# A change to a kernel

A Trainium2 kernel in raw Bass. Each change is traced through the code before it is run; then its result is given, and at the end why.

## The inputs

The reference program's inputs, by name, type and shape:

~~~text
L0_attn_x: float32 [4, 512, 512]
L0_attn_wq_a: float32 [128, 512]
L0_attn_q_a_ln_w: float32 [128]
L0_attn_wq_b: float32 [4096, 128]
L0_attn_wkv_a: float32 [96, 512]
L0_attn_kv_a_ln_w: float32 [32]
L0_attn_wkv_b: float32 [6144, 32]
L0_attn_wo: float32 [512, 4096]
L0_ffn_w_gate: float32 [1376, 512]
L0_ffn_w_up: float32 [1376, 512]
L0_ffn_w_down: float32 [512, 1376]
L0_c: float32 [4, 512]
L0_wmod: float32 [512, 3072]
~~~

## The kernel

This version passes the check below. Parts that the changes do not touch are left out, as marked.

~~~python
from contextlib import ExitStack
import concourse.bass as bass
from concourse import mybir
F32 = mybir.dt.float32
F32R = mybir.dt.float32r
I32 = mybir.dt.int32
BF16 = mybir.dt.bfloat16
ALU = mybir.AluOpType
ACT = mybir.ActivationFunctionType
AX = mybir.AxisListType
P = 128
B, S, D = 4, 512, 512
H, NOPE, ROPE, VD, KVR, QR = 32, 64, 64, 128, 32, 128
HALF = ROPE // 2
I = 1376
TC = S // P
KC = D // P
IC = (I + P - 1) // P
HG = 4
G = H // HG
QD = KVR + ROPE
QW = HG * QD
QA = QR + KVR + ROPE
TRI = P * TC * (TC + 1) // 2
ONE = 1
NEG = -3.0e38
EPS_LN, EPS_RMS, EPS_BIT = 1e-5, 1e-6, 1e-5
MSCALE = 0.1 * 4.852030263919617 + 1.0
SCALE = (NOPE + ROPE) ** -0.5 * MSCALE * MSCALE
SC_ORDER = [3, 2, 0, 1]
# ... lines 31 to 39 stand in the diff
    top = [(nc.sbuf_base + 31) // 32 * 32]
    def place(name, shape, dt=F32, at=None):
        size = 2 if dt is BF16 else 4
        for n in shape[1:]:
            size *= n
        off = top[0] if at is None else at
        t = nc.alloc_sbuf_tensor_at(name, list(shape), dt, offset=off)
        end = (off + size + 31) // 32 * 32
        assert end <= nc.sbuf_usable_end, name
        if at is None:
            top[0] = end
        return t, end
    ident, _ = place("ident", (P, P))
    ones, _ = place("ones", (P, P))
    mask, _ = place("mask", (P, S))
    cos_sb, _ = place("cos_sb", (P, TC, HALF))
    sin_sb, _ = place("sin_sb", (P, TC, 2, HALF))
    junk, e = place("junk", (P, IC * D // 4 // 2), at=top[0])
    below, _ = place("below", (P, 2, KC * I // 4), at=e)
    g_sb, _ = place("g_sb", (P, G, D))
    wq_sb, _ = place("wq_sb", (P, G * QW))
# ... lines 61 to 63 left out
    gate_raw, _ = place("gate_raw", (P, KC, I), at=top[0])
    gate_w, _ = place("gate_w", (P, KC, I), F32R)
    up_raw, _ = place("up_raw", (P, KC, I), at=top[0])
    up_w, _ = place("up_w", (P, KC, I), F32R)
    down_raw, _ = place("down_raw", (P, IC, D), at=top[0])
    down_w, _ = place("down_w", (P, IC, D), F32R)
    bit, _ = place("bit", (P, 32))
    mod_all, _ = place("mod_all", (P, 4, KC, B))
    x_sb, _ = place("x_sb", (P, TC, D))
    wqn_t, _ = place("wqn_t", (NOPE, H, QR), at=top[0])
    ut_sb, _ = place("ut_sb", (P, TC, 2 * D))
    wkn_t, _ = place("wkn_t", (NOPE, H, KVR), at=top[0])
    ga_sb, _ = place("ga_sb", (P, D))
    gb_sb, _ = place("gb_sb", (P, D))
    mod_a, _ = place("mod_a", (P, 2, KC))
    mod_c, _ = place("mod_c", (P, 2, KC))
    qnT, _ = place("qnT", (P, S))
    kt_sb, _ = place("kt_sb", (P, TC, QD))
    k_hi, _ = place("k_hi", (P, S), F32R)
    k_lo, _ = place("k_lo", (P, S), F32R)
    small_a, _ = place("small_a", (P, 96))
    small_c, _ = place("small_c", (P, 96))
    shared = top[0]
    q_hi, e = place("q_hi", (P, 2, S), F32R, at=shared)
    q_lo, e = place("q_lo", (P, 2, S), F32R, at=e)
    rot, e = place("rot", (P, 2, 2, 2, HG, HALF), at=e)
    rb, e = place("rb", (P, 2, TC, HG, KVR), at=e)
    pr, e = place("pr", (P, 2, TRI), at=e)
    pts, e = place("pts", (P, HG, TRI), at=e)
    rsb, e = place("rsb", (P, S), at=e)
    qs, e = place("qs", (P, 2, TC, HG, QD), at=e)
# ... lines 95 to 101 stand in the diff
    stage, _ = place("stage", (P, 2, KC, 2 * D), at=e)
    h2_hi, e = place("h2_hi", (P, KC, S), F32R, at=e)
    h2_lo, e = place("h2_lo", (P, KC, S), F32R, at=e)
    gcopy, e = place("gcopy", (P, 2, S), at=e)
    inter, e = place("inter", (P, 2, S), at=e)
    i_hi, e = place("i_hi", (P, 2, S), F32R, at=e)
    i_lo, e = place("i_lo", (P, 2, S), F32R, at=e)
    qa_sb, e = place("qa_sb", (P, TC, QA), at=e)
    qtok, e = place("qtok", (P, TC, QR), at=e)
    scr, e = place("scr", (P, TC, QR), at=e)
    krot, e = place("krot", (P, 2, TC, 2, HALF), at=e)
    mrow, _ = place("mrow", (B, 6, D), at=e)
    c_t, ce_t, cs_t = small_c[:, 0:16], small_c[:, 16:32], small_c[:, 32:48]
    ctx = ExitStack()
    ps = ctx.enter_context(nc.psum_tensor("ps", [P, 8, 512], F32))
# ... lines 117 to 137 left out
    g_done = sem("g_done")
    below_done = sem("below_done")
    tern_done = sem("tern_done")
    su_sum = sem("su_sum")
    su_sumps = sem("su_sumps")
    su_bit = sem("su_bit")
    su_tern = sem("su_tern")
# ... lines 145 to 159 left out
    xc_done = sem("xc_done")
# ... lines 161 to 172 left out
    qg_abs = sem("qg_abs")
    qg_rot = sem("qg_rot")
    qs_done = sem("qs_done")
    q_tr = sem("q_tr")
    qh_done = sem("qh_done")
    ql_done = sem("ql_done")
    s_done = sem("s_done")
    s_red = sem("s_red")
# ... lines 181 to 184 left out
    pts_dve = sem("pts_dve")
    rs_done = sem("rs_done")
    rb_done = sem("rb_done")
    av_done = sem("av_done")
    r_done = sem("r_done")
    rsb_done = sem("rsb_done")
    ut_done = sem("ut_done")
# ... lines 192 to 195 left out
    up_ps = sem("up_ps")
    gc_done = sem("gc_done")
    in_done = sem("in_done")
    ihi_done = sem("ihi_done")
    ilo_done = sem("ilo_done")
    dn_used = sem("dn_used")
    dn_done = sem("dn_done")
    from_one = [x2_done, y_done, yp_done, y_out, s_done, av_done, pts_act, pts_dve, rsb_done, qg_abs, qg_rot, qh_done,
                ql_done, s_red, ut_done, q_tr, in_done, gw_used, g_done, below_done, tern_done]
    def alone(eng):
# ... lines 206 to 212 stand in the diff
        link(dve.tensor_scalar(t.bitcast(I32), a.bitcast(I32), 1, None, ALU.logical_shift_right))
        linked()
        link(dve.tensor_scalar(y.bitcast(I32), t.bitcast(I32), -1.0, float(0x5f3759df), ALU.mult, ALU.add))
        linked()
        for _ in range(3):
            link(dve.tensor_tensor(t, y, y, ALU.mult))
            linked()
            link(dve.scalar_tensor_tensor(t, t, -0.5, a, ALU.mult, ALU.mult))
            linked()
            link(dve.scalar_tensor_tensor(y, t, 1.5, y, ALU.add, ALU.mult))
            linked()
    def linker(eng, chain, base):
        n = [0]
        def link(ins):
            n[0] += 1
            ins.then_inc(chain, 1)
        def linked():
            eng.wait_ge(chain, base + n[0])
        return n, link, linked
    def pe_rows(pe, bb, half, pair):
        pe.wait_ge(xa_done, (bb + 1) * TC)
        for k in range(2 * half, 2 * half + 2):
            for t in range(TC):
                m = pe.transpose(ps[:, pair + k % 2, t * P:(t + 1) * P], xn_a[:, t, k * P:(k + 1) * P], ident[:])
# ... lines 237 to 244 left out
    def pe_latents_t(pe, bb, pair):
        pe.wait_ge(tok_done, (bb + 1) * 2)
        for t in range(TC):
            m = pe.transpose(ps[:, pair, t * P:(t + 1) * P], qtok[:, t, :], ident[:])
        m.then_inc(lat_tr, 1)
        for t in range(TC):
            m = pe.transpose(ps[0:QD, pair + 1, t * P:(t + 1) * P], kt_sb[:, t, :], ident[:])
# ... lines 252 to 259 left out
    def act_latents(act, bb, pair):
        act.wait_ge(qa_ps, bb + 1)
        act.activation(qa_sb[:].rearrange("p (a t) n -> p a t n", a=2),
                       ps[:, pair:pair + 2, :].rearrange("p a (t n) -> p a t n", t=2)[:, :, :, 0:QA],
                       ACT.Copy).then_inc(qa_done, 1)
    def act_latents_t(act, bb, pair):
        act.wait_ge(lat_tr, bb * 2 + 1)
        act.activation(qnT[:], ps[:, pair, :], ACT.Copy, scale=qln_sb[:, 0:1]).then_inc(qnT_done, 1)
        act.wait_ge(lat_tr, bb * 2 + 2)
        act.activation(k_hi[0:QD, :], ps[0:QD, pair + 1, :], ACT.Copy).then_inc(kh_done, 1)
    def dve_projections(dve, bb):
        n, link, linked = linker(dve, chain_a, bb * N_CHAIN_A)
# ... lines 272 to 274 left out
        def statistics():
            dve.wait_ge(x_in, (bb + 1) * 16)
            for t in range(TC):
                link(dve.bn_stats(small_a[:, 6 * t:6 * t + 6], x_sb[:, t, :]))
        def root():
            linked()
            alone(dve)
            for t in range(TC):
                link(dve.bn_aggr(small_a[:, 24 + 2 * t:26 + 2 * t], small_a[:, 6 * t:6 * t + 6]))
            linked()
            rsqrt(dve, link, linked, small_a[:, 32:36], mv[:, :, 1], small_a[:, 64:68], small_a[:, 72:76], EPS_LN)
        def rows():
            for t in range(TC):
                dve.tensor_scalar(xn_a[:, t, :], x_sb[:, t, :], small_a[:, 24 + 2 * t:25 + 2 * t],
                                  small_a[:, 32 + t:33 + t], ALU.subtract, ALU.mult).then_inc(xa_done, 1)
        def norms():
            dve.wait_ge(qa_done, bb + 1)
            for t in range(TC):
                link(dve.tensor_tensor_reduce(scr[:, t, :], qa_sb[:, t, 0:QR], qa_sb[:, t, 0:QR], 1.0 / QR, 0.0,
                                              ALU.mult, ALU.add, small_a[:, 40 + t:41 + t]))
# ... lines 295 to 315 left out
    def dve_key_low(dve, bb, pair):
        dve.wait_ge(kh_done, bb + 1)
        dve.tensor_tensor(k_lo[0:QD, :], ps[0:QD, pair + 1, :], k_hi[0:QD, :].bitcast(F32),
                          ALU.subtract).then_inc(kl_done, 1)
    with nc.Block() as block:
        @block.sync
        def _(sp):
# ... lines 323 to 331 left out
            sp.dma_start(gate_raw[:], wg.rearrange("(k p) n -> p k n", p=P)).then_inc(su_w[0], 16)
# ... lines 333 to 339 left out
            sp.dma_start(up_raw[:], wu.rearrange("(k p) n -> p k n", p=P)).then_inc(su_w[1], 16)
            sp.dma_start(wq_sb[:].rearrange("p (g a n) -> p g a n", g=G, a=3)[:, :, 1:3, :], wqp).then_inc(su_wqp, 16)
            sp.wait_ge(su_pad, 1)
            sp.dma_start(down_raw[:, 0:IC - 1, :],
                         wd[0:(IC - 1) * P, :].rearrange("(k p) n -> p k n", p=P)).then_inc(su_w[2], 16)
            sp.dma_start(down_raw[0:rows_of(IC - 1), IC - 1, :], wd[(IC - 1) * P:, :]).then_inc(su_w[2], 16)
# ... lines 346 to 350 left out
            sp.dma_start(ga_sb[:], mod_dram[0, 2 * D:3 * D].partition_broadcast(P)).then_inc(ga_in, 16)
            sp.dma_start(gb_sb[:], mod_dram[0, 5 * D:6 * D].partition_broadcast(P)).then_inc(gb_in, 16)
        @block.gpsimd
        def _(pool):
            pool.memset(ident[:], 0.0).then_inc(su_id, 1)
            pool.memset(ones[:], 1.0).then_inc(su_id, 1)
            pool.memset(mask[:], 0.0).then_inc(su_id, 1)
            pool.memset(down_raw[:, IC - 1, :], 0.0).then_inc(su_pad, 1)
# ... lines 359 to 361 left out
            pool.affine_select(out=mask[:], in_=mask[:], compare_op=ALU.is_ge, fill=NEG, base=S - P,
                               pattern=[[-1, S]], channel_multiplier=1).then_inc(su_id, 1)
        @block.scalar
        def _(act):
            act.wait_ge(su_c, 16)
            act.activation(ce_t, c_t, ACT.Exp, scale=-1.0).then_inc(su_exp, 1)
            def sums(n, raw, need):
# ... lines 369 to 371 left out
                for i in range(4):
                    if 4 * n + i >= 1:
                        act.wait_ge(su_sum, 4 * n + i)
                    act.activation(junk[:].bitcast(BF16)[:, 0:q], flat[:, i * q:(i + 1) * q], ACT.Abs,
                                   accum_out=bit[:, 4 * n + i:4 * n + i + 1]).then_inc(su_sum, 1)
            def queries(i):
                act.wait_ge(su_wqps, i + 1)
                act.activation(wq_sb[:].rearrange("p (g a n) -> p g a n", g=G, a=3)[:, 4 * i:4 * i + 4, 0, :],
                               ps[:, 3 - i, :].rearrange("p (g n) -> p g n", g=4), ACT.Copy).then_inc(su_wqsb, 1)
            sums(0, gate_raw, 16)
# ... lines 382 to 385 left out
            sums(1, up_raw, 16)
            act.wait_ge(su_const, 64)
            act_latents_t(act, 0, 6)
            sums(2, down_raw, 32)
            queries(1)
        @block.tensor
        def _(pe):
            def modulation(i):
                pe.wait_ge(su_stage[i % 2], 16 * (i // 2 + 1))
                for n in range(2):
                    if 2 * i + n >= 2:
                        pe.wait_ge(su_modsb, 2 * i + n - 1)
                    for k in range(KC):
                        m = pe.matmul(ps[0:B, n, :], cs_t[:, k * B:(k + 1) * B], stage[:, i % 2, k, n * D:(n + 1) * D],
                                      start=(k == 0), stop=(k == KC - 1))
                    m.then_inc(su_modps, 1)
            def weight_sum(n):
                pe.wait_ge(su_sum, 4 * n + 4)
                pe.matmul(ps[:, 0, n * 4:n * 4 + 4], ones[:], bit[:, 4 * n:4 * n + 4], start=True,
# ... lines 405 to 413 left out
            for n, a in enumerate((0, 1, 3, 4)):
                for k in range(KC):
                    i = (n * KC + k) * B
                    m = pe.transpose(ps[:, 2, i:i + B], mrow[:, a, k * P:(k + 1) * P], ident[0:B, 0:B])
            m.then_inc(su_mt, 1)
            def queries(i):
                for h in range(i * H // 4, (i + 1) * H // 4):
# ... lines 421 to 434 left out
            for n in (1, 2):
                pe.wait_ge(su_bit, 5 * n - 4)
                weight_sum(n)
        @block.vector
        def _(dve):
# ... lines 440 to 444 left out
            dve.tensor_tensor(cs_t, cs_t, c_t, ALU.mult).then_inc(su_silu, 1)
# ... lines 446 to 448 left out
            def thresholds(n):
                dve.wait_ge(su_sumps, n + 1)
                dve.tensor_reduce(bit[:, 12 + n:13 + n], ps[:, 0, n * 4:n * 4 + 4], AX.X, ALU.add).then_inc(su_bit, 1)
                dve.wait_ge(su_bit, n * 5 + 1)
                dve.tensor_scalar(bit[:, 15 + n:16 + n], bit[:, 12 + n:13 + n], 1.0 / (I * D), None,
                                  ALU.mult).then_inc(su_bit, 1)
                dve.wait_ge(su_bit, n * 5 + 2)
                dve.tensor_scalar(bit[:, 18 + n:19 + n], bit[:, 15 + n:16 + n], EPS_BIT, 0.5, ALU.add,
                                  ALU.mult).then_inc(su_bit, 1)
                if n == 0:
                    dve.tensor_copy(bit[:, 24:25], bit[:, 15:16]).then_inc(su_bit, 1)
                else:
                    dve.tensor_tensor(bit[:, 24 + n:25 + n], bit[:, 23 + n:24 + n], bit[:, 15 + n:16 + n],
# ... lines 462 to 477 stand in the diff
            root()
            rows()
            for i in range(6):
                modulation(i)
            dve.wait_ge(su_mt, 1)
            dve.tensor_copy(mod_all[:].rearrange("p a k b -> p (a k b)"), ps[:, 2, 0:4 * KC * B]).then_inc(su_modall, 1)
            dve.wait_ge(su_modall, 1)
            scales = mod_all[:].rearrange("p (e f) k b -> p e f (k b)", f=2)[:, :, 1, :]
            dve.tensor_scalar(scales, scales, 1.0, None, ALU.add).then_inc(su_modall, 1)
            dve.wait_ge(su_modall, 2)
            shifts()
            gates = mrow[:].rearrange("b (e f) n -> b e f n", e=2)[:, :, 2, :]
            size = mrow[:].rearrange("b (e f) n -> b e f n", e=2)[:, :, 0, :]
            dve.scalar_tensor_tensor(size, gates, -1.0, gates, ALU.mult, ALU.max).then_inc(su_gate, 1)
            dve.wait_ge(su_gate, 1)
            dve.tensor_scalar(gates, gates, 0.0, 2.0, ALU.is_ge, ALU.mult).then_inc(su_gate, 1)
            dve.wait_ge(su_gate, 2)
            dve.tensor_scalar(gates, gates, -1.0, None, ALU.add).then_inc(su_gate, 1)
            dve.wait_ge(su_gate, 3)
# ... lines 497 to 511 stand in the diff
        eng.tensor_tensor(h2_lo[:, :, cols], h2[:, :, cols], h2_hi[:, :, cols].bitcast(F32),
                          ALU.subtract).then_inc(h2lo_done, 1)
    def steps(eng, b, step):
        with eng.Fori(0, H // 8 - 1) as it:
            for j in range(8):
                step(b * H + it * 8, b * G + it * 2, it * 2, j, False)
        it = H // 8 - 1
        for j in range(8):
            step(b * H + it * 8, b * G + it * 2, it * 2, j, True)
# ... lines 521 to 525 left out
    START = [("Q", 0), ("Q", 1), ("Q", 2), ("X", 0), ("Q", 3), ("S", 0)]
    def ffn_order(with_next):
        if not with_next:
            return [("F", ic) for ic in range(IC)]
        return [("F", 0), ("F", 1), ("F", 2), ("F", 3), ("R", 0), ("R", 1), ("F", 4), ("L", 0), ("F", 5), ("F", 6),
                ("F", 7), ("T", 0), ("F", 8), ("Q", 0), ("Q", 1), ("F", 9), ("X", 0), ("Q", 2), ("F", 10), ("Q", 3),
                ("S", 0)]
    def parts_of(i):
        return range(2 * i, min(2 * i + 2, 7))
    with nc.Block() as block:
        @block.sync
        def _(sp):
            def batch(b, with_next, first):
                if first:
                    with sp.Fori(0, G) as g:
                        sp.wait_ge(gw_used, ONE + g)
                        alone(sp)
                        sp.dma_start(wo_g[:], wo[:, bass.ds(g * HG, HG), :]).then_inc(gw_in, 16)
                        sp.dma_start(wv_g[:], wv[:, bass.ds(g * HG, HG), :]).then_inc(gw_in, 16)
                if with_next:
# ... lines 546 to 548 left out
                    sp.dma_start(ga_sb[:], mod_dram[b + 1, 2 * D:3 * D].partition_broadcast(P)).then_inc(ga_in, 16)
                for t in range(TC):
                    sp.wait_ge(y_done, ONE + b * TC + t + 1)
                    alone(sp)
                    sp.dma_start(out_v[b, :, t, :], ut_sb[:, t, 0:D]).then_inc(y_out, 16)
                if with_next:
                    sp.dma_start(gb_sb[:], mod_dram[b + 1, 5 * D:6 * D].partition_broadcast(P)).then_inc(gb_in, 16)
# ... lines 556 to 558 left out
        def _(pool):
            def rotate(pb, p, G_par, tc, first):
                pool.wait_ge(qg_rot, ONE + (pb + p + 1) * 2)
                if not first:
# ... lines 563 to 567 left out
            def batch(b, with_next, first):
                def step(ub, gb, gl, j, last):
                    pool.wait_ge(rs_done, ub + j + 1)
                    alone(pool)
                    pool.tensor_copy(rb[:, j // 4, :, j % 4, :],
                                     stat[:, 32 + 4 * (j % 4):36 + 4 * (j % 4)].unsqueeze(2).broadcast_to((P, TC, KVR))
                                     ).then_inc(rb_done, 1)
                    p = j + 7
                    if not (last and p >= 8):
# ... lines 577 to 580 left out
                if with_next:
                    for p in range(7):
                        rotate((b + 1) * H, p, p // 4, p % 4, p < 4)
                for t in range(TC):
                    pool.wait_ge(yp_done, ONE + b * TC + t + 1)
                    pool.tensor_tensor(ut_sb[:, t, 0:D], ut_sb[:, t, D:2 * D], ut_sb[:, t, 0:D],
# ... lines 587 to 591 left out
        def _(act):
            def q_abs(ub, p, first, bank=7):
                act.wait_ge(qg_rot, ONE + (ub + p + 1) * 2)
                if not first:
                    act.wait_ge(q_tr, ONE + ub + 4 * (p // 4 - 1))
                act.activation(qs[:, (p // 4) % 2, p % 4, :, 0:KVR],
                               ps[:, bank, 0:HG * KVR].rearrange("p (h c) -> p h c", h=HG), ACT.Copy).then_inc(qg_abs, 1)
            def q_high(ub, v, bank=5):
# ... lines 600 to 602 left out
                act.activation(q_hi[0:QD, v % 2, :], ps[0:QD, bank, :], ACT.Copy).then_inc(qh_done, 1)
            def exps(ub, x_):
                act.wait_ge(negm, ub + x_ + 1)
                for i, qc in enumerate(SC_ORDER):
                    n = (qc + 1) * P
                    pp = pr[:, x_ % 2, P_OFF[qc]:P_OFF[qc] + n]
                    m = act.activation(pp, pp, ACT.Exp, bias=stat[:, 8 + 4 * (x_ % 2) + qc:9 + 4 * (x_ % 2) + qc],
                                       scale=SCALE, accum_out=stat[:, 16 + 4 * (x_ % 4) + qc:17 + 4 * (x_ % 4) + qc])
                m.then_inc(p_done, 1)
            def batch(b, with_next, first):
                exps(b * H, 0)
                q_high(b * H, 2)
                def step(ub, gb, gl, j, last):
                    g = j // 4
                    if not (last and j + 1 >= 8):
# ... lines 618 to 634 stand in the diff
                act.wait_ge(modc_done, b + 1)
                for t in range(TC):
                    act.wait_ge(trc_done, b * TC + t + 1)
                    cols = slice(t * P, (t + 1) * P)
                    for k in range(KC):
                        m = act.activation(h2[:, k, cols], ps[:, ROW_BANK[t], k * P:(k + 1) * P], ACT.Identity,
                                           bias=mod_c[:, 0, k:k + 1], scale=mod_c[:, 1, k:k + 1])
                    m.then_inc(h2_done, 1)
                    act.wait_ge(h2_done, b * TC + t + 1)
                    act.activation(h2_hi[:, :, cols], h2[:, :, cols], ACT.Copy).then_inc(h2hi_done, 1)
                for n, (kind, ic) in enumerate(ffn_order(with_next)):
# ... lines 646 to 650 left out
                    act.wait_ge(gate_ps, b * IC + ic + 1)
                    if ic >= 2:
                        act.wait_ge(in_done, ONE + b * IC + ic - 1)
                    act.activation(gcopy[0:M, ic % 2, :], ps[0:M, pair, :], ACT.Copy).then_inc(gc_done, 1)
                    act.wait_ge(in_done, ONE + b * IC + ic + 1)
                    if ic >= 2:
                        act.wait_ge(dn_used, b * (IC - 1) + ic - 1)
                    act.activation(i_hi[0:M, ic % 2, :], inter[0:M, ic % 2, :], ACT.Copy).then_inc(ihi_done, 1)
            def piece(bb, kind, i, pair):
# ... lines 660 to 665 left out
                elif kind == "Q":
                    for p in parts_of(i):
                        q_abs(bb * H, p, p < 4, pair + p % 2)
                elif kind == "X":
                    for v in range(2):
                        q_high(bb * H, v, pair + v)
# ... lines 672 to 675 left out
        def _(pe):
            def q_gen(ub, p, gl, bank=None):
                if bank is None:
                    bank = 7
                    pe.wait_ge(qg_abs, ONE + ub + p)
                    pe.wait_ge(qg_rot, ONE + (ub + p) * 2)
                tc = p % 4
                w = wq_sb[:, bass.ds((gl + p // 4) * QW, QW)]
                pe.matmul(ps[:, bank, 0:QW], qnT[:, tc * P:(tc + 1) * P], w, start=True,
                          stop=True).then_inc(qg_done, 1)
            def q_transpose(ub, v, bank=None):
                pe.wait_ge(qs_done, (ub + 4 * (v // 4) + 4) * 2)
                pe.wait_ge(qg_abs, ONE + ub + 4 * (v // 4) + 4)
                if bank is None:
                    bank = 5
                    pe.wait_ge(qh_done, ONE + ub + v)
                    pe.wait_ge(ql_done, ONE + ub + v)
                for tc in range(TC):
                    m = pe.transpose(ps[0:QD, bank, tc * P:(tc + 1) * P], qs[:, (v // 4) % 2, tc, v % 4, :], ident[:])
                m.then_inc(q_tr, 1)
            def scores(ub, w, chunks, base=0, again=True):
                if 3 in chunks:
                    pe.wait_ge(qh_done, ONE + ub + w + 1)
                    pe.wait_ge(ql_done, ONE + ub + w + 1)
                    if base == 0:
                        pe.wait_ge(s_red, ONE + (ub + w) * 4)
                elif again:
                    pe.wait_ge(s_red, ONE + (ub + w) * 4 + 1)
                for qc in chunks:
                    bank, off = SC_BANK[qc]
                    n = (qc + 1) * P
                    o = ps[:, base + bank, off:off + n]
                    q = slice(qc * P, (qc + 1) * P)
# ... lines 709 to 711 left out
            def piece(bb, kind, i, pair):
# ... lines 713 to 718 left out
                elif kind == "Q":
                    if i == 0:
                        pe.wait_ge(qnT_done, bb + 1)
                    for p in parts_of(i):
                        q_gen(bb * H, p, 0, pair + p % 2)
                elif kind == "X":
                    for v in range(2):
                        q_transpose(bb * H, v, pair + v)
                elif kind == "S":
                    pe.wait_ge(kh_done, bb + 1)
                    pe.wait_ge(kl_done, bb + 1)
                    scores(bb * H, 0, SC_ORDER[:3], pair)
            def free(bb, kind, i):
                if kind == "F":
                    pe.wait_ge(in_done, ONE + (bb - 1) * IC + i + 1)
# ... lines 734 to 740 left out
                elif kind == "Q":
                    pe.wait_ge(qg_abs, ONE + bb * H + parts_of(i)[-1] + 1)
                elif kind == "X":
                    pe.wait_ge(qh_done, ONE + bb * H + 2)
                    pe.wait_ge(ql_done, ONE + bb * H + 2)
            def batch(b, with_next, first):
                scores(b * H, 0, SC_ORDER[3:], 4)
                pe.wait_ge(in_done, ONE + b * IC)
                pe.wait_ge(qg_abs, ONE + b * H + 7)
                scores(b * H, 1, SC_ORDER[:3], 6)
                pe.wait_ge(s_red, ONE + (b * H + 1) * 4)
                q_transpose(b * H, 2)
                if not first:
                    pe.wait_ge(yp_done, ONE + (b - 1) * TC + 1)
                scores(b * H, 1, SC_ORDER[3:], 0, False)
                pe.wait_ge(yp_done, ONE + b * TC)
# ... lines 757 to 763 stand in the diff
                def step(ub, gb, gl, j, last):
                    g = j // 4
                    pe.wait_ge(p_done, ub + j + 1)
                    pe.wait_ge(pts_act, ONE + ub + j)
                    pe.wait_ge(pts_dve, ONE + ub + j)
                    for kc in range(TC):
                        for qc in range(kc, TC):
                            off = T_OFF[kc] + (qc - kc) * P
                            m = pe.transpose(ps[:, 2 + off // 512, off % 512:off % 512 + P],
                                             pr[:, j % 2, P_OFF[qc] + kc * P:P_OFF[qc] + (kc + 1) * P], ident[:])
                    m.then_inc(pt_done, 1)
                    if not (last and j + 7 >= 8):
                        if j == 0:
                            pe.wait_ge(s_red, ONE + (ub + 2) * 4)
# ... lines 778 to 783 stand in the diff
                        pe.wait_ge(gw_in, (gb + g + 1) * 32)
                        pe.wait_ge(ut_done, ONE + gb + g)
                        for h in range(HG):
# ... lines 787 to 810 stand in the diff
                        pe.wait_ge(rsb_done, ONE + gb + g + 1)
                        for kc in range(TC):
                            for h in range(HG):
                                m = pe.matmul(ps[h * KVR:(h + 1) * KVR, 6, kc * P:], kt_sb[:, kc, 0:KVR],
                                              pts[:, h, T_OFF[kc]:T_OFF[kc] + S - kc * P],
                                              start=(kc == 0), stop=(kc == TC - 1))
                        m.then_inc(av_done, 1)
                steps(pe, b, step)
                def rows_t(t):
                    pe.wait_ge(xc_done, b * TC + t + 1)
# ... lines 821 to 835 stand in the diff
                    for w, bank, s_ in ((gate_w, pair, gate_ps), (up_w, pair + 1, up_ps)):
                        for k in range(KC):
                            for i, a in enumerate((h2_hi, h2_lo)):
                                m = pe.matmul(ps[0:M, bank, cols], w[:, k, ic * P:ic * P + M], a[:, k, cols],
# ... lines 840 to 846 stand in the diff
                gate_up(1, 6, slice(0, S // 2))
                rows_t(3)
                pe.wait_ge(h2hi_done, (b + 1) * TC)
                pe.wait_ge(h2lo_done, (b + 1) * TC)
                def down(ic):
                    M = rows_of(ic)
                    pe.wait_ge(ihi_done, b * IC + ic + 1)
                    pe.wait_ge(ilo_done, b * IC + ic + 1)
                    for t in range(TC):
                        for n, w in enumerate((i_hi, i_lo)):
                            m = pe.matmul(ps[:, t, :], w[0:M, ic % 2, t * P:(t + 1) * P], down_w[0:M, ic, :],
                                          start=(ic == 0 and n == 0), stop=(ic == IC - 1 and n == 1))
                        if ic == IC - 1:
                            m.then_inc(dn_done, 1)
                    if ic < IC - 1:
                        m.then_inc(dn_used, 1)
                order = ffn_order(with_next)
                for n, (kind, ic) in enumerate(order):
# ... lines 865 to 867 left out
                    if kind == "S":
# ... lines 869 to 872 left out
                    gate_up(ic, pair, slice(S // 2 if ic < 2 else 0, S))
                    if ic >= 1:
                        down(ic - 1)
                if with_next:
                    piece(b + 1, "S", 0, pair)
                down(IC - 1)
# ... lines 879 to 884 left out
        def _(dve):
            def q_rot(ub, p, bank=7):
# ... lines 887 to 891 left out
                dve.tensor_tensor(rot[:, p % 2, 0], xq,
                                  cos_sb[:, tc, :].unsqueeze(1).unsqueeze(1).broadcast_to((P, 2, HG, HALF)),
                                  ALU.mult).then_inc(qg_rot, 1)
                dve.tensor_tensor(rot[:, p % 2, 1], xq,
                                  sin_sb[:, tc].unsqueeze(2).broadcast_to((P, 2, HG, HALF)),
                                  ALU.mult).then_inc(qg_rot, 1)
            def q_low(ub, v, bank=5):
                dve.wait_ge(qh_done, ONE + ub + v + 1)
                dve.tensor_tensor(q_lo[0:QD, v % 2, :], ps[0:QD, bank, :], q_hi[0:QD, v % 2, :].bitcast(F32),
                                  ALU.subtract).then_inc(ql_done, 1)
            def maxes(ub, w, base=0, last_at=None):
                if w >= 2:
                    dve.wait_ge(pt_done, ub + w - 1)
                for i, qc in enumerate(SC_ORDER):
# ... lines 906 to 908 left out
                    bank, off = SC_BANK[qc]
# ... lines 910 to 912 left out
                    n = (qc + 1) * P
                    dve.tensor_tensor_reduce(pr[:, w % 2, P_OFF[qc]:P_OFF[qc] + n], ps[:, bank, off:off + n],
                                             mask[:, S - n:S], 1.0, NEG, ALU.add, ALU.max,
                                             stat[:, 4 * (w % 2) + qc:4 * (w % 2) + qc + 1]).then_inc(s_red, 1)
                dve.wait_ge(s_red, ONE + (ub + w + 1) * 4)
                if w >= 2:
                    dve.wait_ge(p_done, ub + w - 1)
                dve.tensor_scalar(stat[:, 8 + 4 * (w % 2):12 + 4 * (w % 2)], stat[:, 4 * (w % 2):4 + 4 * (w % 2)],
                                  -SCALE, None, ALU.mult).then_inc(negm, 1)
            def batch(b, with_next, first):
                maxes(b * H, 1, 6, (0, 0))
                q_low(b * H, 2)
                def step(ub, gb, gl, j, last):
# ... lines 926 to 932 stand in the diff
                        q_rot(ub, j + 7)
                    if not (last and j + 2 >= 8):
                        maxes(ub, j + 2)
                    if not (last and j + 3 >= 8):
                        q_low(ub, j + 3)
                    if j % 4 == 3:
                        dve.wait_ge(y_out, ONE + b * (16 * TC))
                        dve.wait_ge(av_done, ONE + gb + g + 1)
                        dve.wait_ge(rsb_done, ONE + gb + g + 1)
                        dve.tensor_tensor(ut_sb[:, :, bass.ds((gl + g) * P, P)],
# ... lines 943 to 971 stand in the diff
                                          ALU.add).then_inc(x2_done, 1)
                    for i, t in enumerate(ts):
                        dve.wait_ge(x2_done, ONE + b * TC + t + 1)
                        link(dve.bn_stats(small_c[:, 6 * i:6 * i + 6], ut_sb[:, t, 0:D]))
# ... lines 976 to 989 stand in the diff
                for n, (kind, ic) in enumerate(ffn_order(with_next)):
                    pair = 4 + 2 * (n % 2)
                    if kind == "S":
                        continue
                    if kind != "F":
                        piece(b + 1, kind, ic, pair)
                        continue
                    M = rows_of(ic)
                    dve.wait_ge(gc_done, b * IC + ic + 1)
                    dve.wait_ge(up_ps, b * IC + ic + 1)
                    if ic >= 2:
                        dve.wait_ge(ihi_done, b * IC + ic - 1)
                        dve.wait_ge(ilo_done, b * IC + ic - 1)
                    dve.tensor_tensor(inter[0:M, ic % 2, :], ps[0:M, pair + 1, :], gcopy[0:M, ic % 2, :],
                                      ALU.mult).then_inc(in_done, 1)
                    dve.wait_ge(ihi_done, b * IC + ic + 1)
                    if ic >= 2:
                        dve.wait_ge(dn_used, b * (IC - 1) + ic - 1)
                    dve.tensor_tensor(i_lo[0:M, ic % 2, :], inter[0:M, ic % 2, :], i_hi[0:M, ic % 2, :].bitcast(F32),
                                      ALU.subtract).then_inc(ilo_done, 1)
# ... lines 1010 to 1012 left out
                if with_next:
                    piece(b + 1, "S", 0, pair)
                dve.wait_ge(gb_in, (b + 1) * 16)
                for t in range(TC):
                    dve.wait_ge(dn_done, b * TC + t + 1)
                    dve.scalar_tensor_tensor(ut_sb[:, t, D:2 * D], ps[:, t, :], bit[:, 26:27], gb_sb[:], ALU.mult,
                                             ALU.mult).then_inc(yp_done, 1)
                assert n_c[0] == N_CHAIN_C, n_c[0]
            def piece(bb, kind, i, pair):
                if kind == "T":
                    dve_key_low(dve, bb, pair)
                elif kind == "Q":
                    for p in parts_of(i):
                        q_rot(bb * H, p, pair + p % 2)
                elif kind == "X":
                    for v in range(2):
                        q_low(bb * H, v, pair + v)
                elif kind == "S":
                    maxes(bb * H, 0, pair)
# ... lines 1032 to 1035 left out
def rope_tables():
# ... lines 1037 to 1043 left out
    hi = high + 0.001 if low == high else float(high)
    ramp = np.clip((np.arange(HALF, dtype=np.float32) - low) / (hi - low), 0.0, 1.0)
# ... lines 1046 to 1048 left out
    freqs = np.outer(np.arange(S, dtype=np.float32), inv_freq)
    cos, sin = np.cos(freqs).astype(np.float32), np.sin(freqs).astype(np.float32)
    return cos, np.ascontiguousarray(np.stack([sin, -sin], 1))
def kernel(L0_attn_x, L0_attn_wq_a, L0_attn_q_a_ln_w, L0_attn_wq_b, L0_attn_wkv_a, L0_attn_kv_a_ln_w, L0_attn_wkv_b,
# ... lines 1053 to 1057 left out
    wq = np.asarray(L0_attn_wq_b).reshape(H, NOPE + ROPE, QR)
    wkv = np.asarray(L0_attn_wkv_b).reshape(H, NOPE + VD, KVR)
    kv_a = np.asarray(L0_attn_wkv_a)
    wa = con(np.concatenate([np.asarray(L0_attn_wq_a), kv_a[:KVR], kv_a[KVR::2], kv_a[KVR + 1::2]], 0).T)
    pe = wq[:, NOPE:].reshape(G, HG, HALF, 2, QR)
    cos, sin2 = rope_tables()
    arrays = {
# ... lines 1065 to 1068 left out
        "wqp": con(pe.transpose(4, 0, 3, 1, 2).reshape(QR, G, 2, HG * HALF)),
# ... lines 1070 to 1088 left out
~~~

## The check

Each version is built for the chip and then run in the instruction-level simulator with its race detector on. The run must end, and the outputs must be finite and agree with the reference within bounds. A version can fail by a data race, a semaphore race, a deadlock, NaN or inf, wrong values, a read of memory that it has not written, or a refusal by the build. The simulator fills memory that was never written with NaN and refuses most reads of bytes that still belong to an earlier tile. The race detector takes semaphore waits and drains, with what follows from them, as order. Queue order serves between TensorE's matmuls and transposes, except in the row-tile case below; on another engine it does not order a compute instruction's write after an earlier compute instruction's read, whatever the distance. It also counts as data races, when nothing orders them, two engines on one PSUM bank and 32-partition quadrant, reads included; two matmuls from different row tiles of one tiling mode into one bank and quadrant; and two Pool instructions in which different Q7 cores both read or both write the same 16 partitions, the cores being counted from each operand's start partition. A wait on an engine's compute instruction covers its earlier compute instructions. Most reads of SBUF or PSUM bytes last written under another tensor's name are refused, padding included.

## Change 1, to the kernel above

~~~diff
--- before.py
+++ after.py
@@ -31,9 +31,12 @@
 SC_BANK = {3: (0, 0), 2: (1, 0), 0: (1, 384), 1: (0, 0)}
 P_OFF = {3: 0, 2: 512, 0: 896, 1: 1024}
 T_OFF = {0: 0, 1: 512, 3: 896, 2: 1024}
-ACT_COLS = 1024
+PTS_COLS = {("act", False): (S, TRI), ("dve", False): (0, S), ("act", True): (0, 2 * S), ("dve", True): (2 * S, TRI)}
 DVE_AFTER = {1: (0, 1), 2: (2, 3), 5: (4,), 6: (5,)}
-ROW_BANK = (4, 5, 0, 1)
+OUT_AT = {1: [(0, [0])], 2: [(0, [1])], 3: [(0, [2])], 4: [(0, [3, 4])], 5: [(0, [5]), (1, [0, 1])],
+          6: [(0, [6]), (1, [2, 3, 4])], 7: [(1, [5, 6]), (2, [0, 1, 2, 3])]}
+OUT_BANK = (7, 5, 0, 1)
+ROW_BANK = (4, 5, 2, 3)
 def rows_of(ic):
     return min(P, I - ic * P)
 def adaln_block(nc, x, wa, wqn, wkn, wqp, wv, wo, wg, wu, wd, qln, kvln, cT, wmod, cos, sin2, out, mod_dram):
@@ -95,7 +98,7 @@
     stat, e = place("stat", (P, 64), at=e)
     wo_g, e = place("wo_g", (P, HG, D), at=e)
     wv_g, e = place("wv_g", (P, HG, KVR), at=e)
-    below_p, e = place("below_p", (P, 2, IC * D // H), BF16, at=e)
+    below_p, e = place("below_p", (P, IC * D // H), BF16, at=e)
     xn, e = place("xn", (P, TC, D), at=shared)
     h2, e = place("h2", (P, KC, S), at=e)
     xn_a, hT = xn, h2
@@ -206,7 +209,7 @@
         eng.sem_inc(waits_passed, 1)
     x_v = x.rearrange("b (t p) d -> b p t d", p=P)
     out_v = out.rearrange("b (t p) d -> b p t d", p=P)
-    N_CHAIN_A, N_CHAIN_C = 50, 48
+    N_CHAIN_A, N_CHAIN_C = 50, 36
     def rsqrt(dve, link, linked, y, v, a, t, eps):
         link(dve.tensor_scalar(a, v, eps, None, ALU.add))
         linked()
@@ -462,16 +465,18 @@
                                       ALU.mult).then_inc(su_bit, 1)
                 dve.wait_ge(su_bit, n * 5 + 3)
                 dve.tensor_scalar(bit[:, 21 + n:22 + n], bit[:, 18 + n:19 + n], -1.0, None, ALU.mult).then_inc(su_bit, 1)
-            def ternary_gate():
-                rf, wf = (a[:].rearrange("p a b -> p (a b)") for a in (gate_raw, gate_w))
+            def ternary(n, raw, w):
+                rf, wf = (a[:].rearrange("p a b -> p (a b)") for a in (raw, w))
                 q = rf.shape[1] // 4
                 for i in range(4):
                     sl = slice(i * q, (i + 1) * q)
-                    if i >= 2:
-                        dve.wait_ge(su_tern, 2 * i - 2)
-                    dve.tensor_scalar(below[:, i % 2, :], rf[:, sl], bit[:, 21:22], None, ALU.is_lt).then_inc(su_tern, 1)
-                    dve.wait_ge(su_tern, 2 * i + 1)
-                    dve.scalar_tensor_tensor(wf[:, sl], rf[:, sl], bit[:, 18:19], below[:, i % 2, :],
+                    done = (4 * n + i) * 2
+                    if done >= 4:
+                        dve.wait_ge(su_tern, done - 2)
+                    dve.tensor_scalar(below[:, i % 2, :], rf[:, sl], bit[:, 21 + n:22 + n], None,
+                                      ALU.is_lt).then_inc(su_tern, 1)
+                    dve.wait_ge(su_tern, done + 1)
+                    dve.scalar_tensor_tensor(wf[:, sl], rf[:, sl], bit[:, 18 + n:19 + n], below[:, i % 2, :],
                                              ALU.is_gt, ALU.subtract).then_inc(su_tern, 1)
             shifts, statistics, root, rows, norms, latents = dve_projections(dve, 0)
             statistics()
@@ -497,15 +502,17 @@
             dve.scalar_tensor_tensor(gates, size, 0.25, gates, ALU.max, ALU.mult).then_inc(su_gate, 1)
             thresholds(0)
             dve.wait_ge(su_bit, 5)
-            ternary_gate()
+            ternary(0, gate_raw, gate_w)
             norms()
             dve.wait_ge(su_const, 64)
             latents()
             dve_key_low(dve, 0, 6)
             thresholds(1)
+            dve.wait_ge(su_bit, 10)
+            ternary(1, up_raw, up_w)
             thresholds(2)
             dve.wait_ge(su_bit, 15)
-            dve.wait_ge(su_tern, 8)
+            dve.wait_ge(su_tern, 16)
     def low(eng, b, t):
         eng.wait_ge(h2hi_done, b * TC + t + 1)
         cols = slice(t * P, (t + 1) * P)
@@ -618,17 +625,17 @@
                         exps(ub, j + 1)
                     act.wait_ge(pt_done, ub + j + 1)
                     act.wait_ge(av_done, ONE + gb + g)
-                    act.activation(pts[:, j % 4, 0:ACT_COLS],
-                                   ps[:, 2:5, :].rearrange("p a n -> p (a n)")[:, 0:ACT_COLS],
+                    lo, hi = PTS_COLS["act", first]
+                    act.activation(pts[:, j % 4, lo:hi], ps[:, 2:5, :].rearrange("p a n -> p (a n)")[:, lo:hi],
                                    ACT.Copy).then_inc(pts_act, 1)
+                    if j % 4 == 3:
+                        act.wait_ge(r_done, gb + g + 1)
+                        act.activation(rsb[:], ps[:, 6, :], ACT.Copy).then_inc(rsb_done, 1)
                     if not (last and j + 3 >= 8):
                         q_high(ub, j + 3)
                     if first and j % 4 == 1:
                         act.wait_ge(gw_used, ONE + gb + g + 1)
                         act.activation(g_sb[:, bass.ds(gl + g, 1), :], ps[:, 6:7, :], ACT.Copy).then_inc(g_done, 1)
-                    if j % 4 == 3:
-                        act.wait_ge(r_done, gb + g + 1)
-                        act.activation(rsb[:], ps[:, 6, :], ACT.Copy).then_inc(rsb_done, 1)
                     if not (last and j + 7 >= 8):
                         q_abs(ub, j + 7, False)
                 steps(act, b, step)
@@ -757,7 +764,7 @@
                 alone(pe)
                 def out_rows(t, gs):
                     for g in gs:
-                        m = pe.matmul(ps[:, t, :], ut_sb[:, t, g * P:(g + 1) * P], g_sb[:, g, :],
+                        m = pe.matmul(ps[:, OUT_BANK[t], :], ut_sb[:, t, g * P:(g + 1) * P], g_sb[:, g, :],
                                       start=(g == 0), stop=(g == G - 1))
                     if G - 1 in gs:
                         m.then_inc(op_done, 1)
@@ -778,6 +785,15 @@
                         q_gen(ub, j + 7, gl)
                     if not (last and j + 2 >= 8):
                         scores(ub, j + 2, SC_ORDER[:3])
+                    if j % 4 == 3:
+                        if first:
+                            pe.wait_ge(g_done, ONE + gb + g + 1)
+                        pe.wait_ge(rb_done, ub + j + 1)
+                        pe.wait_ge(ut_done, ONE + gb + g)
+                        for qc in range(TC):
+                            m = pe.transpose(ps[:, 6, qc * P:(qc + 1) * P],
+                                             rb[:, g, qc].rearrange("p h c -> p (h c)"), ident[:])
+                        m.then_inc(r_done, 1)
                     if not (last and j + 3 >= 8):
                         q_transpose(ub, j + 3)
                     if first and j % 4 == 1:
@@ -787,24 +803,22 @@
                             m = pe.matmul(ps[h * KVR:(h + 1) * KVR, 6, :], wv_g[:, h, :], wo_g[:, h, :],
                                           start=True, stop=True)
                         m.then_inc(gw_used, 1)
-                    if j % 4 == 3:
-                        if first:
-                            pe.wait_ge(g_done, ONE + gb + g + 1)
-                        pe.wait_ge(rb_done, ub + j + 1)
-                        pe.wait_ge(ut_done, ONE + gb + g)
-                        for qc in range(TC):
-                            m = pe.transpose(ps[:, 6, qc * P:(qc + 1) * P],
-                                             rb[:, g, qc].rearrange("p h c -> p (h c)"), ident[:])
-                        m.then_inc(r_done, 1)
                     if not (last and j + 2 >= 8):
                         scores(ub, j + 2, SC_ORDER[3:])
-                    if last and j == 6:
-                        pe.wait_ge(s_red, ONE + (ub + H // 4) * 4)
+                    if last and j == 1:
+                        pe.wait_ge(qg_abs, ONE + ub + 8)
+                        pe.wait_ge(qg_rot, ONE + (ub + 8) * 2)
                         pe.wait_ge(g_done, ONE + G)
+                        pe.wait_ge(ut_done, ONE + gb)
+                    if last and j == 5:
+                        pe.wait_ge(qh_done, ONE + ub + 8)
+                        pe.wait_ge(ql_done, ONE + ub + 8)
                         pe.wait_ge(ut_done, ONE + gb + 1)
-                        out_rows(0, range(G - 1))
                     if last and j == 7:
-                        out_rows(1, range(G - 1))
+                        pe.wait_ge(s_red, ONE + (ub + 8) * 4)
+                    if last:
+                        for t, gs in OUT_AT.get(j, ()):
+                            out_rows(t, gs)
                     if j % 4 == 3:
                         pe.wait_ge(pts_act, ONE + ub + j + 1)
                         pe.wait_ge(pts_dve, ONE + ub + j + 1)
@@ -821,15 +835,14 @@
                     for k in range(KC):
                         m = pe.transpose(ps[:, ROW_BANK[t], k * P:(k + 1) * P], xn[:, t, k * P:(k + 1) * P], ident[:])
                     m.then_inc(trc_done, 1)
-                out_rows(2, range(2))
+                out_rows(3, range(2))
                 pe.wait_ge(ut_done, ONE + (b + 1) * G)
                 out_rows(0, [G - 1])
                 out_rows(1, [G - 1])
-                out_rows(2, range(2, G))
-                out_rows(3, range(G // 2))
+                out_rows(2, range(4, G))
+                out_rows(3, range(2, G))
                 rows_t(0)
                 rows_t(1)
-                out_rows(3, range(G // 2, G))
                 rows_t(2)
                 def gate_up(ic, pair, cols):
                     M = rows_of(ic)
@@ -840,7 +853,7 @@
                                               start=(k == 0 and i == 0), stop=(k == KC - 1 and i == 1))
                         if cols.stop == S:
                             m.then_inc(s_, 1)
-                pe.wait_ge(tern_done, ONE + 2 * H)
+                pe.wait_ge(tern_done, ONE + H)
                 pe.wait_ge(h2hi_done, b * TC + 2)
                 pe.wait_ge(h2lo_done, b * TC + 2)
                 gate_up(0, 4, slice(0, S // 2))
@@ -926,7 +939,9 @@
                     g = j // 4
                     dve.wait_ge(pt_done, ub + j + 1)
                     dve.wait_ge(av_done, ONE + gb + g)
-                    dve.tensor_copy(pts[:, j % 4, ACT_COLS:TRI], ps[:, 4, 0:TRI - ACT_COLS]).then_inc(pts_dve, 1)
+                    lo, hi = PTS_COLS["dve", first]
+                    dve.tensor_copy(pts[:, j % 4, lo:hi],
+                                    ps[:, 2:5, :].rearrange("p a n -> p (a n)")[:, lo:hi]).then_inc(pts_dve, 1)
                     dve.reciprocal(stat[:, 32 + 4 * (j % 4):36 + 4 * (j % 4)],
                                    stat[:, 16 + 4 * (j % 4):20 + 4 * (j % 4)]).then_inc(rs_done, 1)
                     if not (last and j + 7 >= 8):
@@ -943,29 +958,22 @@
                                           ps[:, 6, :].rearrange("p (t n) -> p t n", t=TC),
                                           rsb[:].rearrange("p (t n) -> p t n", t=TC), ALU.mult).then_inc(ut_done, 1)
                     if first:
-                        u = ub + j
-                        dve.wait_ge(tern_done, ONE + u * 2)
-                        parts = []
-                        for n, raw, w in ((1, up_raw, up_w), (2, down_raw, down_w)):
-                            q = raw[:].shape[1] * raw[:].shape[2] // H
-                            parts.append((n, q) + tuple(a[:].rearrange("p a b -> p (a b)")[:, bass.ds(u * q, q)]
-                                                        for a in (raw, w)))
-                        for n, q, raw, w in parts:
-                            dve.tensor_scalar(below_p[:, n - 1, 0:q], raw, bit[:, 21 + n:22 + n], None,
-                                              ALU.is_lt).then_inc(below_done, 1)
-                        for n, q, raw, w in parts:
-                            dve.wait_ge(below_done, ONE + u * 2 + n)
-                            dve.scalar_tensor_tensor(w, raw, bit[:, 18 + n:19 + n], below_p[:, n - 1, 0:q], ALU.is_gt,
-                                                     ALU.subtract).then_inc(tern_done, 1)
+                        u, q = ub + j, IC * D // H
+                        raw, w = (a[:].rearrange("p a b -> p (a b)")[:, bass.ds(u * q, q)] for a in (down_raw, down_w))
+                        dve.wait_ge(tern_done, ONE + u)
+                        dve.tensor_scalar(below_p[:], raw, bit[:, 23:24], None, ALU.is_lt).then_inc(below_done, 1)
+                        dve.wait_ge(below_done, ONE + u + 1)
+                        dve.scalar_tensor_tensor(w, raw, bit[:, 20:21], below_p[:], ALU.is_gt,
+                                                 ALU.subtract).then_inc(tern_done, 1)
                 steps(dve, b, step)
                 n_c, link, linked = linker(dve, chain_c, b * N_CHAIN_C)
                 dve.tensor_copy(mod_c[:], mod_all[:, 2:4, :, b]).then_inc(modc_done, 1)
                 dve.wait_ge(ga_in, (b + 1) * 16)
-                for ts in ((0, 1), (2,), (3,)):
+                for ts in ((0, 1, 2), (3,)):
                     w = len(ts)
                     for t in ts:
                         dve.wait_ge(op_done, b * TC + t + 1)
-                        link(dve.tensor_tensor(ut_sb[:, t, 0:D], ps[:, t, :], ga_sb[:], ALU.mult))
+                        link(dve.tensor_tensor(ut_sb[:, t, 0:D], ps[:, OUT_BANK[t], :], ga_sb[:], ALU.mult))
                     linked()
                     for t in ts:
                         dve.tensor_tensor(ut_sb[:, t, 0:D], ut_sb[:, t, 0:D], x_sb[:, t, :],
@@ -976,14 +984,14 @@
                     linked()
                     alone(dve)
                     for i in range(w):
-                        link(dve.bn_aggr(small_c[:, 12 + 2 * i:14 + 2 * i], small_c[:, 6 * i:6 * i + 6]))
+                        link(dve.bn_aggr(small_c[:, 20 + 2 * i:22 + 2 * i], small_c[:, 6 * i:6 * i + 6]))
                     linked()
-                    var = small_c[:, 12:12 + 2 * w].rearrange("p (t e) -> p t e", e=2)[:, :, 1]
-                    rsqrt(dve, link, linked, small_c[:, 16:16 + w], var, small_c[:, 20:20 + w],
-                          small_c[:, 24:24 + w], EPS_LN)
+                    var = small_c[:, 20:20 + 2 * w].rearrange("p (t e) -> p t e", e=2)[:, :, 1]
+                    rsqrt(dve, link, linked, small_c[:, 28:28 + w], var, small_c[:, 32:32 + w],
+                          small_c[:, 36:36 + w], EPS_LN)
                     for i, t in enumerate(ts):
-                        dve.tensor_scalar(xn[:, t, :], ut_sb[:, t, 0:D], small_c[:, 12 + 2 * i:13 + 2 * i],
-                                          small_c[:, 16 + i:17 + i], ALU.subtract, ALU.mult).then_inc(xc_done, 1)
+                        dve.tensor_scalar(xn[:, t, :], ut_sb[:, t, 0:D], small_c[:, 20 + 2 * i:21 + 2 * i],
+                                          small_c[:, 28 + i:29 + i], ALU.subtract, ALU.mult).then_inc(xc_done, 1)
                 dve.wait_ge(h2lo_done, b * TC + 3)
                 low(dve, b, 3)
                 pieces = dve_projections(dve, b + 1) if with_next else []
~~~

### Trace

1. Hunks in order.
 - Constants: `ACT_COLS` becomes `PTS_COLS`; new `OUT_AT` and `OUT_BANK = (7, 5, 0, 1)`; `ROW_BANK` becomes `(4, 5, 2, 3)`.
 - `below_p` loses its 2-slot axis.
 - `N_CHAIN_C` goes from 48 to 36.
 - `ternary_gate` becomes `ternary(n, raw, w)`, called for gate and up; `su_tern` ends at 16.
 - ACT step: `pts` column split; the `rsb` copy moves ahead of `q_high`.
 - PE: `out_rows` uses `OUT_BANK`; the `r_done` transposes move ahead of `q_transpose`; the last-iteration waits move to j = 1, 5, 7.
 - PE tail: order of `out_rows`; `tern_done` threshold is ONE + H.
 - DVE: `pts` split, one ternary per step, statistics groups (0,1,2) and (3,), `small_c` columns.

2. `PTS_COLS`. TRI = 128*4*5/2 = 1280. Flattened banks 2:5 give bank 2 = 0..511, bank 3 = 512..1023, bank 4 = 1024..1279. With first true, ACT reads 0..1023 (banks 2, 3) and DVE 1024..1279 (bank 4). With first false, ACT reads 512..1279 (banks 3, 4) and DVE 0..511 (bank 2). Do the two engines meet in a bank? No: the split falls on bank edges in both modes. PE waits `pts_act` and `pts_dve` before the next transposes. Writes into `pts` follow `av_done`.

3. Setup ternary. Each quarter is 4*1376/4 = 1376 columns for both raw tensors, which is the width of `below`. For n=0, i=2, done = 4 and the wait is 2, so the read of slot 0 at i=0 has ended. For n=1, i=0, done = 8 and the wait is 6, which covers the slot 0 read of i=2. For n=1, i=3, done = 14, wait 12, then 15, and the end is 16. Does ACT still read `up_raw` when DVE overwrites it as `up_w` at the same offset? `thresholds(1)` waits `su_sumps` 2, PE waited `su_sum` 8, and ACT had waited for the load, so the chain holds. `below` ends 2816 + 11008 = 13824 bytes after the start of `g_sb`, inside its 16384; `g_sb` is written only in the next block, after these uses.

4. Per-step ternary. q = 11*512/32 = 176. At u=0 the wait is 1, which is the initial value. The stt waits `below_done` 2, then `tern_done` becomes 2. At u=31 `tern_done` ends at 33 = ONE + H, which PE now waits for. `bit` columns 23 and 20 are the n=2 columns. `wait_ge(tern_done, ONE + u)` protects the reuse of `below_p`. This closes.

5. `N_CHAIN_C`. Each group links w multiplies, w `bn_stats`, w `bn_aggr` and the 12 of `rsqrt` (3 + 3*3). Over the groups this is 3*4 + 2*12 = 36, as written. In `small_c`, stats take 0..17, aggregates 20..25, y 28..30, a 32..34, t 36..38, with no overlap.

6. Moved reciprocal transposes. At j=3 PE waits `g_done` ONE+gb+1, `rb_done` ub+4 and `ut_done` ONE+gb, then writes bank 6. Can ACT waiting for `r_done` before `q_high(ub, 6)` block PE? PE issues the r transposes before `q_transpose(ub, 6)`, whose `qh_done` ONE+ub+6 comes from ACT's step j=2. `rb_done` needs DVE's reciprocal of step 3, which comes after `pt_done` ub+4, already issued by PE. No cycle here.

7. Last iteration on PE, waits at j=1. Here ub = b*32+24, gb = b*8+6, gl = 6. The last `q_gen` is p=7 at j=0, so `qg_abs` ONE+ub+8 and `qg_rot` ONE+(ub+8)*2 are produced by ACT and DVE in step 0; bank 7 is then free. `ut_done` ONE+gb stands for the groups already finished. The remaining line is `pe.wait_ge(g_done, ONE + G)`, value 9.

8. Who raises `g_done`, and when? Only ACT's `if first and j % 4 == 1`, after `act.wait_ge(gw_used, ONE + gb + g + 1)`, with one increment per group. `gw_used` comes from PE's own `if first and j % 4 == 1`. With 8 steps per trip these are j=1 (g=0) and j=5 (g=1). In batch 0 the three `Fori` trips give 6 increments on top of the initial one: 7. The last trip's j=1 gives the seventh group: 8. The eighth group needs PE's gw matmuls at j=5 of that same trip.

9. Does another line supply the missing increment early? The sync loop waits `gw_used` ONE+g before loading group g, so the eighth load comes only after seven groups are used, and its matmuls stand in PE's j=5 code. The waits at r time agree: at j=3 of the last trip PE asks for ONE+6+0+1 = 8, and only at j=7 for 9. `last and j == 1` is not restricted to later batches, since `steps` runs the last trip for every batch, the first included. PE in batch 0 therefore stops at j=1 with `g_done` at 8, wanting 9, while ACT at j=5 would wait for `gw_used` 9, which PE has not reached. The former code asked for 9 at j=6, after the j=5 matmuls. The cycle is closed.

10. Remaining bank changes, briefly. `out_rows(0)` in bank 7 follows the qg waits. `out_rows(1)` in bank 5 starts at j=5 after `qh_done` and `ql_done` ONE+ub+8. Bank 0 at j=7 follows `s_red` ONE+(ub+8)*4. `rows_t(1)` rewrites bank 5 only after `xc_done` b*TC+2, later than DVE's read of row 1. `rows_t(2)` and `rows_t(3)` use banks 2 and 3, whose `pts` readers PE waited for at j=7. `gate_up(1, 6, ...)` uses bank 7 after row 0 has been read. No conflict shows here.

11. Weighing. Banks, chain counts, and the setup ternary hold on the printed lines. The `g_done` wait at j=1 asks for an increment that depends on PE's own later instruction, on every schedule, in the first batch. No race was found ahead of that point. The forecast is a hang, with PE blocked, then ACT, DVE, Pool and sync behind it.

Verdict before the run: it deadlocks (chance of passing: 3 in 100).

### Result

The version deadlocked.

~~~text
DeadlockException: Deadlock detected!
simulate(): machine quiescent with 5 timeline(s) still parked — deadlock:
  Core 0: PE waits for ACT, ACT waits for PE.
  The program has branches, so an instruction said to be still to come may never run.
  Core 0: PE is stuck at I-3583 (EventSemaphore, just before kernel.py:767): g_done (Sem122) is 8 and must be >= 9. ACT I-1705 (Activation, kernel.py:638) would add 1, but comes 27 instructions after I-1667, where ACT is stuck.
  Core 0: ACT is stuck at I-1667 (EventSemaphore, just before kernel.py:629): pt_done (Sem167) is 26 and must be >= 27. PE I-3597 (Matmult, kernel.py:779) would add 1, but comes 12 instructions after I-3583, where PE is stuck; 37 more instructions would add to it.
  Core 0: SP is stuck at I-588 (EventSemaphore, just before kernel.py:555): x2_done (Sem137) is 1 and must be >= 5. DVE I-7720 (TensorTensor, kernel.py:979) would add 1, but comes 94 instructions after I-7594, where DVE is stuck; 11 more instructions would add to it.
  Core 0: DVE is stuck at I-7594 (EventSemaphore, just before kernel.py:943): pt_done (Sem167) is 26 and must be >= 27. PE I-3597 (Matmult, kernel.py:779) would add 1, but comes 12 instructions after I-3583, where PE is stuck; 37 more instructions would add to it.
  Core 0: PL is stuck at I-851 (EventSemaphore, just before kernel.py:579): rs_done (Sem170) is 26 and must be >= 27. DVE I-7596 (Reciprocal, kernel.py:945) would add 1, but comes 2 instructions after I-7594, where DVE is stuck; 37 more instructions would add to it.
~~~

## Trying a fix

Steps 7 to 9 found it: `g_done` is 8 and must be >= 9, wanted by `pe.wait_ge(g_done, ONE + G)` at j = 1. `OUT_AT` reads groups 0 to 6 only, so 8 suffices; group 7 stays covered by the wait at j = 7.

~~~diff
--- before.py
+++ after.py
@@ -809,5 +809,5 @@
                         pe.wait_ge(qg_abs, ONE + ub + 8)
                         pe.wait_ge(qg_rot, ONE + (ub + 8) * 2)
-                        pe.wait_ge(g_done, ONE + G)
+                        pe.wait_ge(g_done, ONE + G - 1)
                         pe.wait_ge(ut_done, ONE + gb)
                     if last and j == 5:
~~~

The seventh group's matmuls stand earlier in PE's step j = 1, so count 8 can arrive. Increment 9 is ordered after this wait through `gw_used`, so the threshold brings no semaphore race. The first batch waits for 9 at j = 7, before `out_rows(0, [G - 1])`. The remaining risk is a race or count in the new tail, statistics or bank plan that the deadlock hid; the printed waits appear to cover these. Chance of passing: 85 in 100.

The patched version passed the check.

The run confirms that 8 at j = 1 ends the deadlock and that the checker finds no race or wrong value behind it; nothing was run on a chip. The patch cures the fault and keeps the early rows. It asks for more than it must at j = 1: group 6 is first read at j = 6, so 7 would do at j = 1, since the first batch already waits for 8 at j = 3.

## Why change 1 failed

A wait must not need an increment that depends on a later instruction of the waiting engine; this follows from the code and the message. Before the change the wait for ONE + G stood at j = 6, behind PE's own j = 5 matmuls for the last group.

A chip would hang too: the Trainium skill, "Debugging Trainium Hangs", names unsatisfiable semaphore waits as a cause of hangs (not run).

The trace in hindsight. The forecast was right, and steps 7 to 9 decided it. Step 9 places ACT's own wait at j = 5 ("would wait for `gw_used` 9"), while the message shows it parked earlier, on `pt_done` 27; the step's wording allows this. The pass of the patched version settles for the checker the bank, chain-count and ternary doubts of steps 2 to 6 and 10, since those lines are unchanged in it. Some reasons in steps 3 and 7 rest on code partly left out, such as the full `weight_sum` and `q_rot`.

To carry over. When consumer work is pulled earlier into a pipelined step, recount each moved wait's threshold at its new place in every batch that runs it, the first included, and check that every needed increment can arise without a later instruction of the waiting engine.
